# A change to a kernel

A Trainium2 kernel in raw Bass for eight cores. Each change is traced through the code before it is run; then its result is given, and at the end why.

## The inputs

From the reference program:

~~~python
kernel_name = 'mk_recurrent_d1_jaxref_1024_68e8c8'
def setup_inputs(seed: int = 0):
    np.random.seed(seed)
    _w = jnp.asarray
    def _L0_attn_setup():
        import jax, jax.numpy as jnp
        import numpy as np
        BASE = 10000.0
        NUM_HEADS = 16
        HEAD_DIM = 64
        def make_R(num_tokens, head_dim, base):
            pos = jnp.arange(num_tokens)
            rel = (pos[None, :] - pos[:, None]).astype(jnp.float32)
            pos_idx = jnp.arange(0, head_dim, 2).astype(jnp.float32)
            div_term = base ** (-pos_idx / head_dim)
            div2 = jnp.repeat(div_term, 2)
            angle_rates = rel[..., None] * div2
            even = jnp.arange(head_dim) % 2 == 0
            return jnp.where(even, jnp.sin(angle_rates), jnp.cos(angle_rates))
        key = jax.random.key(seed)
        ks = jax.random.split(key, 8)
        b, s, d_in, d_out = (4, 1024, 1024, 1024)
        h, hd = (NUM_HEADS, HEAD_DIM)
        scale = 0.02
        return {'x': jax.random.normal(ks[0], (b, s, d_in), jnp.float32), 'Wq': jax.random.normal(ks[1], (d_out, d_in), jnp.float32) * scale, 'Wk': jax.random.normal(ks[2], (d_out, d_in), jnp.float32) * scale, 'Wv': jax.random.normal(ks[3], (d_out, d_in), jnp.float32) * scale, 'Wo': jax.random.normal(ks[4], (d_out, d_out), jnp.float32) * scale, 'bo': jax.random.normal(ks[5], (d_out,), jnp.float32) * scale, 'u': jax.random.normal(ks[6], (h, hd), jnp.float32), 'v': jax.random.normal(ks[7], (h, hd), jnp.float32)}
    _L0_attn_in = _L0_attn_setup()
    def _L0_ffn_setup():
        import jax, jax.numpy as jnp
        import numpy as np
        D_MODEL, D_FF, N_EXPERTS, TOP_K = (1024, 4096, 8, 2)
        key = jax.random.key(seed)
        k0, k1, k2, k3 = jax.random.split(key, 4)
        x = jax.random.normal(k0, (2, 2048, D_MODEL), dtype=jnp.float32)
        Wg = jax.random.normal(k1, (D_MODEL, N_EXPERTS), dtype=jnp.float32) * 0.02
        W1 = jax.random.normal(k2, (N_EXPERTS, D_MODEL, D_FF), dtype=jnp.float32) * 0.02
        b1 = jnp.zeros((N_EXPERTS, D_FF), dtype=jnp.float32)
        W2 = jax.random.normal(k3, (N_EXPERTS, D_FF, D_MODEL), dtype=jnp.float32) * 0.02
        b2 = jnp.zeros((N_EXPERTS, D_MODEL), dtype=jnp.float32)
        return {'x': x, 'Wg': Wg, 'W1': W1, 'b1': b1, 'W2': W2, 'b2': b2}
    _L0_ffn_in = _L0_ffn_setup()
    _d = {
        "L0_attn_x": _L0_attn_in["x"],
        "L0_attn_Wq": _L0_attn_in["Wq"],
        "L0_attn_Wk": _L0_attn_in["Wk"],
        "L0_attn_Wv": _L0_attn_in["Wv"],
        "L0_attn_Wo": _L0_attn_in["Wo"],
        "L0_attn_bo": _L0_attn_in["bo"],
        "L0_attn_u": _L0_attn_in["u"],
        "L0_attn_v": _L0_attn_in["v"],
        "L0_ffn_Wg": _L0_ffn_in["Wg"],
        "L0_ffn_W1": _L0_ffn_in["W1"],
        "L0_ffn_b1": _L0_ffn_in["b1"],
        "L0_ffn_W2": _L0_ffn_in["W2"],
        "L0_ffn_b2": _L0_ffn_in["b2"],
    }
    _x0 = _d["L0_attn_x"]
    _d["L0_attn_x"] = jax.random.normal(jax.random.fold_in(jax.random.key(seed), 1), (16, 2048, 1024), dtype=_x0.dtype)
    del _x0
    return _d
~~~

## The kernel

This version passes the check below. Parts that the changes do not touch are left out, as marked.

~~~python
import contextlib
import numpy as np
import concourse.bass as bass
import concourse.mybir as mybir
from concourse.bass_utils import run_bass_kernel_spmd
F32 = mybir.dt.float32
BF16 = mybir.dt.bfloat16
U32 = mybir.dt.uint32
AF = mybir.ActivationFunctionType
ALU = mybir.AluOpType
AX = mybir.AxisListType
NB = 2
S = 2048
D = 1024
H = 16
HD = 64
HP = H // 2
NE = 8
DF = 4096
T = NB * S
NTT = T // 128
NDT = D // 128
EXP_BIAS = -20.0
NU = NB * HP
UPB = 8
UPU = 64
NUNIT = NU * UPU
FILL = ("K0", "Q0", "S0", "K1", "Q1", "S1", "K2", "Q2", "S2", "K3", "Q3", "S3",
        "V0", "V1", "V2", "V3", "V4", "V5", "V6", "V7")
FILL_END = (16, 32, 42, 50, 66, 76, 84, 100, 110, 118, 134, 140, 144, 152, 160, 168, 176, 184, 192, 200)
NG = len(FILL)
# ... lines 32 to 37 stand in the diff
    names = []
    for name, end in zip(FILL, FILL_END):
        if U == NU - 1 and name[0] == "V":
            continue
        before = (end if U < NU - 1 or name != "S3" else 136) - (1 if name[0] == "V" else 2)
# ... lines 43 to 45 left out
BLK = 256
RT = BLK // 128
NBLK = (2 * T + NE * (BLK - 1)) // BLK
NCH = NBLK * 4
# ... lines 50 to 62 stand in the diff
    x_d = dram("x", (T, D), F32, "ExternalInput")
    wqT_d = dram("wqT", (D, D), F32, "ExternalInput")
    wkT_d = dram("wkT", (D, D), F32, "ExternalInput")
    wvT_d = dram("wvT", (D, D), F32, "ExternalInput")
# ... lines 67 to 69 left out
    ucol_d = dram("ucol", (128, HP), F32, "ExternalInput")
    vcol_d = dram("vcol", (128, HP), F32, "ExternalInput")
    tcc_d = dram("tcc", (128, S), F32, "ExternalInput")
    tsn_d = dram("tsn", (128, S), F32, "ExternalInput")
# ... lines 74 to 80 stand in the diff
    w2_d = dram("w2", (NE, DF, D), F32, "ExternalInput")
    btab_d = dram("btab", (NE * 128, 32 + D), F32, "ExternalInput")
    out_d = dram("out", (T, D), F32, "ExternalOutput")
    wvbf_hbm = dram("wvbf_scr", (D, D), BF16, "Internal")
    w1_hbm = dram("w1_scr", (NE * 4 * 128, 8 * 1024), BF16, "Internal")
# ... lines 86 to 92 stand in the diff
        es.enter_context(nc.allow_low_precision(
            reason="bf16 matmul operands with fp32 accumulation; bf16 staging within measured tolerance"))
        def sem(name):
            return es.enter_context(nc.semaphore(name))
        d_cst_sp = sem("d_cst_sp")
        d_cst_gp = sem("d_cst_gp")
        d_wg = sem("d_wg")
        d_idn = sem("d_idn")
        d_wvbf = sem("d_wvbf")
        d_x = [sem(f"d_x{i}") for i in range(4)]
# ... lines 103 to 111 stand in the diff
        d_w1 = [sem(f"d_w1_{i}") for i in range(4)]
        d_w2 = [sem(f"d_w2_{i}") for i in range(4)]
        d_xsT = [sem("d_xsT0"), sem("d_xsT1")]
# ... lines 115 to 122 left out
        v_self = sem("v_self")
        v_cst = sem("v_cst")
# ... lines 125 to 128 left out
        v_O = sem("v_O")
        v_route = sem("v_route")
        a_self = sem("a_self")
        a_xh = sem("a_xh")
        a_xnf = sem("a_xnf")
# ... lines 134 to 138 left out
        t_gate = sem("t_gate")
        t_rank = sem("t_rank")
        t_grp = sem("t_grp")
        t_score = sem("t_score")
        t_av = sem("t_av")
        a_exp = sem("a_exp")
        v_grp = sem("v_grp")
# ... lines 146 to 151 stand in the diff
        v_y = sem("v_y")
        t_s = sem("t_s")
        a_t1 = sem("a_t1")
# ... lines 155 to 159 left out
        def sb_in(stack):
            def sb(name, shape, dt):
                return stack.enter_context(nc.sbuf_tensor(name, list(shape), dt))
            return sb
        sb = sb_in(es)
        ones1 = sb("ones1", (1, 128), BF16)
        cst = sb("cst", (128, 2), F32)
        w1c = sb("w1c", (128, NTT), F32)
        w2c = sb("w2c", (128, NTT), F32)
        pos1 = sb("pos1", (128, NTT), U32)
# ... lines 170 to 176 stand in the diff
            xnT = sb2("xnT", (128, NDT * T), BF16)
            wqT_b = sb2("wqT_b", (128, NDT * D), BF16)
            wkT_b = sb2("wkT_b", (128, NDT * D), BF16)
            wvq = [sb2(f"wvq{i}", (128, NDT * 256), BF16) for i in range(2)]
# ... lines 181 to 188 stand in the diff
            ident = sb2("ident_s", (128, 128), BF16)
            wg_f = sb2("wg_f", (128, NDT * NE), F32)
            wg_hl = sb2("wg_hl", (128, NDT * 2 * NE), BF16)
            ltri = sb2("ltri_s", (128, 128), BF16)
            ones = sb2("ones_s", (128, 128), BF16)
            rtab = sb2("rtab_s", (128, C_END), F32)
            esP1 = contextlib.ExitStack()
            with esP1:
# ... lines 197 to 205 stand in the diff
                r_lo = sbp("r_lo", (128, NTT * NE), F32)
                r_lg = sbp("r_lg", (128, NTT * NE), F32)
                r_eq = sbp("r_eq", (128, NTT * NE), F32)
                r_o1 = sbp("r_o1", (128, NTT * NE), F32)
                r_o2 = sbp("r_o2", (128, NTT * NE), F32)
                r_lg2 = sbp("r_lg2", (128, NTT * NE), F32)
                r_o = sbp("r_o", (128, (NTT + 1) * NE), BF16)
                r_pos = sbp("r_pos", (128, (NTT + 1) * NE), F32)
                r_m1 = sbp("r_m1", (128, NTT), F32)
                r_m2 = sbp("r_m2", (128, NTT), F32)
# ... lines 216 to 223 left out
                r_es = sbp("r_es", (128, NBLK), F32)
                r_es2 = sbp("r_es2", (128, NBLK), F32)
                r_same = sbp("r_same", (128, NBLK), F32)
                r_esg = sbp("r_esg", (128, NBLK), F32)
            Qbuf = [[sb2(f"Qbuf{u}_{i}", (128, S), BF16) for i in range(2)] for u in range(2)]
            vaug = [sb2(f"vaug{i}", (128, 2 * 16 * 192), BF16) for i in range(2)]
            z_sb = [sb2(f"z_sb{i}", (128, 512), BF16) for i in range(2)]
            t1c = [sb2(f"t1c{i}", (128, 512), BF16) for i in range(2)]
# ... lines 232 to 236 left out
            psA_ = [es2.enter_context(nc.psum_tensor(f"psA_{i}", [128, 512], F32)) for i in range(2)]
            psP_ = [es2.enter_context(nc.psum_tensor(f"psP_{i}", [128, 512], F32)) for i in range(2)]
# ... lines 239 to 241 left out
            psR = psA_[1][:, 0:(NTT + 1) * NE]
        es3 = contextlib.ExitStack()
        with es3:
# ... lines 245 to 254 left out
            psH = [es3.enter_context(nc.psum_tensor(f"psH{i}", [128, 512], F32)) for i in range(NPH)]
            psO = [es3.enter_context(nc.psum_tensor(f"psO{i}", [128, D], F32)) for i in range(RT)]
        es4 = contextlib.ExitStack()
        with es4:
# ... lines 259 to 272 left out
            psS = [es4.enter_context(nc.psum_tensor(f"psS{i}", [128, D], F32)) for i in range(4)]
        N_CST_SP = 6 * 16
        N_CST_GP = 8 * 16
        block = es.enter_context(nc.Block())
        @block.sync
        def _(sp):
            def x_load(g):
                if g >= 4:
                    sp.wait_ge(a_xnf, g - 3)
                sp.dma_start(out=xt[g % 4][:], in_=x_d[g * 128:(g + 1) * 128, :]).then_inc(d_x[g % 4], 16)
# ... lines 283 to 287 left out
            x_load(2)
            x_load(3)
            sp.dma_start(out=ucol[:], in_=ucol_d).then_inc(d_cst_sp, 16)
            sp.dma_start(out=vcol[:], in_=vcol_d).then_inc(d_cst_sp, 16)
# ... lines 292 to 309 stand in the diff
                qi = n % 4
# ... lines 311 to 316 stand in the diff
                    sp.wait_ge(t_f, 32 * (k - 1))
                for r in range(RT):
# ... lines 319 to 334 stand in the diff
                    xs_load(1)
                sp.wait_ge(v_ctx, 8 * (U + 1))
                sp.dma_start(out=ctx_hbm[hp * 128:(hp + 1) * 128, b * S:(b + 1) * S],
# ... lines 338 to 347 left out
            for i in range(2):
                sp.wait_ge(d_ctx[i], 16 * (NU // 2))
# ... lines 350 to 374 left out
        def _(gp):
            for w_sb_, w_d_ in ((wkT_b, wkT_d), (wqT_b, wqT_d)):
                gp.wait_ge(a_xnf, 4)
                gp.dma_start(out=w_sb_.ap().rearrange("p (dt n) -> p dt n", dt=NDT),
                             in_=w_d_.rearrange("(dt p) n -> p dt n", p=128)).then_inc(d_cst_gp, 16)
            gp.dma_start(out=tcc[:], in_=tcc_d).then_inc(d_cst_gp, 16)
            gp.dma_start(out=tsn[:], in_=tsn_d).then_inc(d_cst_gp, 16)
# ... lines 382 to 414 stand in the diff
                if k >= 2:
                    gp.wait_ge(d_xsT[k % 2], 32 * (k // 2))
                for r in range(RT):
                    gp.indirect_dma_start(out=xg[k % 2][:, r * D:(r + 1) * D], out_offset=None, in_=xn_hbm,
                                          in_offset=bass.IndirectOffsetOnAxis(ap=idxt[:, RT * k + r:RT * k + r + 1], axis=0),
                                          ).then_inc(d_xg[k % 2], 16)
            wlim = gp.to_reg(NE * 4 * 128 - 1)
            def w1_gather(c):
                k, fq = c // 4, c % 4
                if fq == 0:
# ... lines 425 to 427 left out
                    gp.indirect_dma_start(out=bt[k % 2][:], out_offset=None, in_=btab_d,
                                          in_offset=bass.IndirectOffsetOnAxis(ap=idxb[:, k:k + 1], axis=0),
# ... lines 430 to 432 left out
                gp.indirect_dma_start(out=W1r[fq][:], out_offset=None, in_=w1_hbm,
                                      in_offset=bass.IndirectOffsetOnAxis(ap=idxw[:, c:c + 1], axis=0),
                                      bounds_check=wlim, oob_is_err=False).then_inc(d_w1[fq], 16)
            def w2_gather(c):
                k, fq = c // 4, c % 4
                if k >= 1:
                    gp.wait_ge(t_s2, RT * (c - 3))
                gp.indirect_dma_start(out=W2r[fq][:], out_offset=None, in_=w2_hbm,
                                      in_offset=bass.IndirectOffsetOnAxis(ap=idxw[:, c:c + 1], axis=0),
# ... lines 442 to 451 stand in the diff
                    gp.wait_ge(t_av, NUNIT)
                w1_gather(c)
                w2_gather(c - 2)
                if c % 4 == 3 and c // 4 + 2 < NBLK:
# ... lines 456 to 460 left out
            gp.wait_ge(v_y, RT * NBLK)
            gp.wait_ge(d_ctx[0], 16 * (NU // 2))
            gp.wait_ge(d_ctx[1], 16 * (NU // 2))
            gp.dma_start(out=woT_b.ap().rearrange("p (dt n) -> p dt n", dt=NDT),
                         in_=woT_d.rearrange("(dt p) n -> p dt n", p=128)).then_inc(d_wo, 16)
            gp.wait_ge(d_ys[0], 16 * ((NBLK + 1) // 2))
            gp.wait_ge(d_ys[1], 16 * (NBLK // 2))
            for i in range(NTT):
# ... lines 469 to 471 left out
                gp.indirect_dma_start(out=y1[i % 3][:], out_offset=None, in_=ys_hbm,
                                      in_offset=bass.IndirectOffsetOnAxis(ap=pos1[:, i:i + 1], axis=0),
                                      ).then_inc(d_y1[i % 3], 16)
                gp.indirect_dma_start(out=y2[i % 3][:], out_offset=None, in_=ys_hbm,
                                      in_offset=bass.IndirectOffsetOnAxis(ap=pos2[:, i:i + 1], axis=0),
                                      ).then_inc(d_y2[i % 3], 16)
        @block.tensor
        def _(pe):
# ... lines 480 to 487 left out
            def hi_transpose(g):
                pe.wait_ge(a_xh, g + 1)
# ... lines 490 to 497 left out
            for g in range(NTT):
# ... lines 499 to 504 left out
                              wg_hl[:, dt * 16:(dt + 1) * 16], start=(dt == 0), stop=False)
                pe.wait_ge(a_lo, g + 1)
                for dt in range(NDT):
# ... lines 508 to 533 stand in the diff
                                   xnT[:, t0:t0 + 512], start=(dt == 0), stop=(dt == NDT - 1))
                    if dt == NDT - 1:
                        mm.then_inc(t_grp, 1)
                    yield 2
                    if kind == "K" and idx > 0 and dt == 3:
# ... lines 539 to 558 stand in the diff
                                       wvq[P % 2][:, dt * 256:(dt + 1) * 256],
                                       start=(dt == 0), stop=(dt == NDT - 1))
# ... lines 561 to 575 stand in the diff
            def scores(n):
                U, r = n // UPU, n % UPU
                ig, hh, jp = r // 16, (r // 8) % 2, r % 8
# ... lines 579 to 585 stand in the diff
                                   Kbuf[U % 2][hh][:, (2 * jp + s) * 128:(2 * jp + s + 1) * 128],
                                   Qbuf[U % 2][hh][:, ig * 512:(ig + 1) * 512], start=True, stop=True)
                mm.then_inc(t_score, 1)
            def attend(n):
# ... lines 590 to 594 left out
                for s in range(2):
                    jt = 2 * jp + s
                    v0 = (U % 2) * 3072 + jt * 192 + 64 * hh
# ... lines 598 to 605 stand in the diff
            scores(1)
            for U in range(NU):
                nxt = fill(U + 1) if U + 1 < NU else None
                spent = 0
                for r in range(UPU):
                    n = U * UPU + r
# ... lines 612 to 617 stand in the diff
            def s1(c):
                k = c // 4
                if c % 4 == 0:
                    pe.wait_ge(d_xsT[k % 2], 16 * RT * (k // 2 + 1))
                pe.wait_ge(d_w1[c % 4], 16 * (k + 1))
                for ft in range(8):
# ... lines 624 to 626 left out
                    for dt in range(NDT):
                        mm = pe.matmul(psH[n % NPH][:, 0:BLK],
# ... lines 629 to 631 left out
                    mm.then_inc(t_f, 1)
            def s2(c):
# ... lines 634 to 636 left out
                if c == 0:
                    pe.wait_ge(v_ctx, 8 * NU)
                if c % 4 == 0 and k > 0:
                    pe.wait_ge(v_y, RT * k)
                for rt in range(RT):
                    for ft in range(8):
                        for half in range(2):
                            mm = pe.matmul(psO[rt][:, half * 512:(half + 1) * 512],
# ... lines 645 to 658 left out
            for i in range(NTT):
# ... lines 660 to 668 left out
                for hp in range(HP):
                    for half in range(2):
                        mm = pe.matmul(psS[i % 4][:, half * 512:(half + 1) * 512],
# ... lines 672 to 676 left out
        def _(act):
            act.wait_ge(v_cst, 1)
            step = 0
            def lo_evac(g):
                act.wait_ge(t_lo, g + 1)
                if g >= 2:
                    act.wait_ge(t_gate, g - 1)
                act.activation(loT[g % 2][:], psL[g % 2], AF.Copy).then_inc(a_lo, 1)
            for g in range(NTT):
                r = rs[g % 2]
                act.wait_ge(v_stat, g + 1)
                if g >= 2:
                    act.wait_ge(a_xnf, g - 1)
                act.activation(r[:, 0:1], mv[g % 3][:, 1:2], AF.Ln, bias=cst[:, 0:1], scale=1.0).then_inc(a_self, 1)
                step += 1
                act.wait_ge(a_self, step)
                act.activation(r[:, 1:2], r[:, 0:1], AF.Exp, bias=0.0, scale=-0.5).then_inc(a_self, 1)
                step += 1
                act.wait_ge(a_self, step)
                act.activation(r[:, 2:3], mv[g % 3][:, 2:3], AF.Copy, scale=r[:, 1:2]).then_inc(a_self, 1)
# ... lines 697 to 699 left out
                if g >= 3:
                    act.wait_ge(d_xn[g % 3], 16 * (g // 3))
                    act.wait_ge(t_hi, g - 2)
                    act.wait_ge(v_xl, g - 2)
                act.activation(xh[g % 3][:], xt[g % 4][:], AF.Identity, bias=r[:, 2:3], scale=r[:, 1:2]).then_inc(a_xh, 1)
                if g >= 2:
                    act.wait_ge(v_xl, g - 1)
                act.activation(xnf[g % 2][:], xt[g % 4][:], AF.Identity, bias=r[:, 2:3],
                               scale=r[:, 1:2]).then_inc(a_xnf, 1)
# ... lines 709 to 716 stand in the diff
                    act.wait_ge(t_av, n - 2)
                act.activation(exp_sb[n % 3][:], psS_[n % 2][:], AF.Exp, bias=cst[:, 1:2]).then_inc(a_exp, 1)
            act.wait_ge(t_av, NUNIT)
            for c in range(NCH):
# ... lines 721 to 725 left out
                for ft in range(8):
# ... lines 727 to 729 left out
                    act.activation(hb[c % 3][:, ft * BLK:(ft + 1) * BLK], psH[n % NPH][:, 0:BLK], AF.Relu,
                                   bias=bt[k % 2][:, f:f + 1]).then_inc(a_h, 1)
            act.wait_ge(v_y, RT * NBLK)
            act.wait_ge(t_s2, RT * NCH)
            act.wait_ge(d_ys[0], 16 * ((NBLK + 1) // 2))
            act.wait_ge(d_ys[1], 16 * (NBLK // 2))
            act.wait_ge(d_ctx[0], 16 * (NU // 2))
            act.wait_ge(d_ctx[1], 16 * (NU // 2))
            for i in range(NTT):
# ... lines 739 to 741 left out
                act.activation(t1[i % 2][:], y1[i % 3][:], AF.Copy, scale=w1c[:, i:i + 1]).then_inc(a_t1, 1)
# ... lines 743 to 746 left out
        @block.vector
        def _(v):
            v.memset(ones1[:], 1.0)
# ... lines 750 to 756 stand in the diff
            def split_wg(step):
                wgf3 = wg_f.ap().rearrange("p (dt e) -> p dt e", e=NE)
                whl3 = wg_hl.ap().rearrange("p (dt e) -> p dt e", e=2 * NE)
# ... lines 760 to 765 left out
            def lo_part(g):
                v.wait_ge(a_xnf, g + 1)
# ... lines 768 to 773 left out
                v.tensor_tensor(xl[g % 2][:], xnf[g % 2][:], xh[g % 3][:], ALU.subtract).then_inc(v_xl, 1)
            for g in range(NTT):
# ... lines 776 to 781 left out
                if g >= 3:
                    v.wait_ge(a_xnf, g - 2)
# ... lines 784 to 864 left out
            v.tensor_tensor(cmps, r_eb.ap().unsqueeze(1).to_broadcast([128, NBLK, NE]),
                            rtab[:, C_SIO:C_IOW].rearrange("p (s e) -> p s e", e=NE), ALU.is_le).then_inc(v_self, 1)
# ... lines 867 to 869 left out
            v.tensor_tensor(e3(r_lg), r_pos[:, 0:NTT * NE].rearrange("p (t e) -> p t e", e=NE),
                            r_base.ap().unsqueeze(1).to_broadcast(SH), ALU.add).then_inc(v_self, 1)
            step += 1
            v.wait_ge(v_self, step)
            v.tensor_scalar(r_es2[:], r_es[:], float(NE - 1), None, ALU.min).then_inc(v_self, 1)
# ... lines 875 to 877 left out
            v.tensor_tensor(r_same[:, 1:NBLK], r_es2[:, 1:NBLK], r_es2[:, 0:NBLK - 1], ALU.is_equal).then_inc(v_self, 1)
# ... lines 879 to 882 left out
            v.tensor_tensor(r_lg2[:], r_o2[:], r_lg[:], ALU.mult).then_inc(v_self, 1)
            step += 1
            v.wait_ge(v_self, step)
            v.reduce_sum(r_m1[:], e3(r_lo), axis=AX.X)
            v.reduce_sum(r_m2[:], e3(r_lg2), axis=AX.X)
# ... lines 888 to 896 stand in the diff
            v.tensor_copy(idxb[:], r_es[:]).then_inc(v_route, 1)
            for i in range(3):
                v.wait_ge(d_xn[i], 16 * ((NTT - 1 - i) // 3 + 1))
            for L in range(2):
                v.memset(vaug[L].ap().rearrange("p (j c) -> p j c", c=192)[:, :, 64:128], 1.0)
            def evac(U, name):
                hp, kind, idx = U % HP, name[0], int(name[1])
                ps = psP_[0] if kind == "K" else psP_[1]
                sl = slice(idx * 512, (idx + 1) * 512)
                Kb, Qb = Kbuf[U % 2], Qbuf[U % 2]
                v.wait_ge(t_grp, pos(U, name))
                if idx == 0 and U >= 2:
                    v.wait_ge(t_score, UPU * (U - 1))
                if kind == "K":
                    v.tensor_copy(Kb[0][0:64, sl], ps[0:64, :])
                    v.tensor_copy(Kb[1][64:128, sl], ps[64:128, :]).then_inc(v_grp, 1)
                elif kind == "Q":
                    v.tensor_scalar(z_sb[idx % 2][:], ps[:], vcol[:, hp:hp + 1], None, ALU.add).then_inc(v_z, 1)
# ... lines 915 to 925 stand in the diff
                va = vaug[P % 2].ap().rearrange("p (u j c) -> p u j c", u=2, j=16)
                ps = psP_[jt % 2][:, 0:256].rearrange("p (u h c) -> p u h c", u=2, h=2)
                v.wait_ge(t_grp, count)
                if jt == 0 and P >= 2:
                    v.wait_ge(t_av, UPU * (2 * P - 2))
                v.tensor_copy(va[:, :, jt, 0:64], ps[:, :, 0, :])
                v.tensor_copy(va[:, :, jt, 128:192], ps[:, :, 1, :]).then_inc(v_grp, 1)
            def drain(U, name):
                if name[0] == "V":
# ... lines 935 to 949 stand in the diff
                        continue
                    B = m // UPB
                    BU, hh, ig = B // 8, B % 2, (B % 8) // 2
                    o, oc = 64 * hh, 64 * (1 - hh)
                    if part == 0:
                        v.wait_ge(t_av, m + 1)
# ... lines 956 to 959 left out
                    else:
# ... lines 961 to 963 left out
                        v.tensor_tensor(ctx_buf[BU % 2][o:o + 64, ig * 512:(ig + 1) * 512],
                                        psA_[B % 2][o:o + 64, :], rec[o:o + 64, :], ALU.mult).then_inc(v_ctx, 1)
            v.wait_ge(a_exp, NUNIT)
            v.wait_ge(t_av, NUNIT)
            for k in range(NBLK):
# ... lines 969 to 971 left out
                for rt in range(RT):
                    v.wait_ge(t_s2, RT * (4 * k + 3) + rt + 1)
                    v.tensor_tensor(ysb[k % 2][:, rt * D:(rt + 1) * D], psO[rt][:], bt[k % 2][:, 32:32 + D],
                                    ALU.add).then_inc(v_y, 1)
# ... lines 976 to 1006 left out
def host_prep(inputs):
# ... lines 1008 to 1018 left out
    consts = {
# ... lines 1020 to 1025 left out
    ucol = np.zeros((128, HP), np.float32)
    vcol = np.zeros((128, HP), np.float32)
# ... lines 1028 to 1039 left out
    consts["tcc"] = f(np.tile(cos_t, (4, 1)))
# ... lines 1041 to 1051 left out
    rtab = np.zeros((128, C_END), np.float32)
    rtab[:, C_KEY:C_THR] = np.tile(8.0 - np.arange(NE), NTT)[None]
    rtab[:, C_THR:C_TRI] = np.tile(BLK * np.arange(KB), NE)[None]
    rtab[:, C_TRI:C_SIO] = np.tril(np.ones((NE, NE))).reshape(1, -1)
# ... lines 1056 to 1064 stand in the diff
def kernel(**inputs):
    import ml_dtypes
    consts, xs = host_prep(inputs)
# ... lines 1068 to 1073 stand in the diff
    res = run_bass_kernel_spmd(nc, in_maps, core_ids=list(range(8)))
    outs = [r["out"].reshape(NB, S, D) for r in res.results]
    return np.concatenate(outs, 0)
~~~

## The check

Each version is built for the chip and then run in the instruction-level simulator with its race detector on. The run must end, and the outputs must be finite and agree with the reference within bounds. A version can fail by a data race, a semaphore race, a deadlock, NaN or inf, wrong values, a read of memory that it has not written, or a refusal by the build. The simulator fills memory that was never written with NaN and refuses most reads of bytes that still belong to an earlier tile.

## Change 1, to the kernel above

~~~diff
--- before.py
+++ after.py
@@ -32,6 +32,10 @@
 FILL_UNITS = 58
 def pos(U, name):
     return 8 + U * NG + FILL.index(name) + 1
+def vpos(U, name):
+    return 4 + (U - 1) * NG + FILL.index(name) + 1
+def apos(name):
+    return 8 + [f for f in FILL if f[0] != "S"].index(name) + 1
 def target(U, r):
     return min(FILL_END[-1] if U < NU - 1 else 136, FILL_END[-1] * (r + 1) // FILL_UNITS)
 def done_in(U, r):
@@ -50,13 +54,17 @@
 NPH = 8 - 2 * RT
 KB = -(-T // BLK)
 XROWS = NBLK * BLK
+NSL = XROWS // 128
+HOT = 128 + 2 * NSL
+WV_AT = 24
 C_KEY = 0
 C_THR = C_KEY + NTT * NE
 C_TRI = C_THR + NE * KB
 C_SIO = C_TRI + NE * NE
 C_IOW = C_SIO + NBLK * NE
 C_IOB = C_IOW + NCH
-C_END = C_IOB + NBLK
+C_TT = C_IOB + NBLK
+C_END = C_TT + NTT
 def build(nc):
     def dram(name, shape, dt, kind):
         return nc.dram_tensor(name, list(shape), dt, kind=kind).ap()
@@ -74,7 +82,7 @@
     pab_d = dram("pab", (64, S), F32, "ExternalInput")
     ident_d = dram("ident", (128, 128), BF16, "ExternalInput")
     ltri_d = dram("ltri", (128, 128), BF16, "ExternalInput")
-    tokid_d = dram("tokid", (128, NTT), U32, "ExternalInput")
+    iota_d = dram("iota", (128, 128), BF16, "ExternalInput")
     rtab_d = dram("rtab", (128, C_END), F32, "ExternalInput")
     wg_d = dram("wg", (D, NE), F32, "ExternalInput")
     w1_d = dram("w1", (NE, D, DF), F32, "ExternalInput")
@@ -86,7 +94,6 @@
     w2_hbm = dram("w2_scr", (NE * 4 * 128, 8 * 1024), BF16, "Internal")
     xn_hbm = dram("xn_scr", (T, D), BF16, "Internal")
     ctx_hbm = dram("ctx_scr", (D, T), BF16, "Internal")
-    tok_hbm = dram("tok_scr", (XROWS, 1), U32, "Internal")
     ys_hbm = dram("ys_scr", (XROWS, D), BF16, "Internal")
     es = contextlib.ExitStack()
     with es:
@@ -103,9 +110,6 @@
         d_xn = [sem(f"d_xn{i}") for i in range(3)]
         d_wv = [sem("d_wv0"), sem("d_wv1")]
         d_ctx = [sem("d_ctx0"), sem("d_ctx1")]
-        d_fill = sem("d_fill")
-        d_sc = sem("d_sc")
-        d_tok = sem("d_tok")
         d_xg = [sem("d_xg0"), sem("d_xg1")]
         d_cv = [sem(f"d_cv{i}") for i in range(8)]
         d_bt = [sem("d_bt0"), sem("d_bt1")]
@@ -146,6 +150,12 @@
         v_z = sem("v_z")
         v_qs = sem("v_qs")
         v_ctx = sem("v_ctx")
+        a_grp = sem("a_grp")
+        a_z = sem("a_z")
+        v_dec = sem("v_dec")
+        v_hot = sem("v_hot")
+        t_inv = sem("t_inv")
+        v_idx = sem("v_idx")
         t_f = sem("t_f")
         t_s2 = sem("t_s2")
         a_h = sem("a_h")
@@ -170,7 +180,7 @@
         pos2 = sb("pos2", (128, NTT), U32)
         idxw = sb("idxw", (128, NCH), U32)
         idxb = sb("idxb", (128, NBLK), U32)
-        idxt = sb("idxt", (128, XROWS // 128), U32)
+        idxt = sb("idxt", (128, NSL), U32)
         es2 = contextlib.ExitStack()
         with es2:
             sb2 = sb_in(es2)
@@ -181,8 +191,9 @@
             tcc = sb2("tcc_s", (128, S), BF16)
             tsn = sb2("tsn_s", (128, S), BF16)
             Kbuf = [[sb2(f"Kbuf{u}_{i}", (128, S), BF16) for i in range(2)] for u in range(2)]
-            ztok = sb2("ztok", (128, XROWS // 128), U32)
-            tokid = sb2("tokid_s", (128, NTT), U32)
+            iota = sb2("iota_s", (128, 128), BF16)
+            rowf = sb2("rowf", (128, 2 * NSL), F32)
+            slot = [sb2(f"slot{i}", (128, 2 * NTT), F32) for i in range(3)]
             ucol = sb2("ucol_s", (128, HP), F32)
             vcol = sb2("vcol_s", (128, HP), F32)
             pswap = sb2("pswap_s", (128, 128), BF16)
@@ -197,9 +208,10 @@
                 sbp = sb_in(esP1)
                 xt = [sbp(f"xt{i}", (128, D), F32) for i in range(4)]
                 xnf = [sbp(f"xnf{i}", (128, D), F32) for i in range(2)]
-                xh = [sbp(f"xh{i}", (128, D), BF16) for i in range(3)]
                 xl = [sbp(f"xl{i}", (128, D), BF16) for i in range(2)]
                 loT = [sbp(f"loT{i}", (128, NDT * 128), BF16) for i in range(2)]
+                xh = [sbp(f"xh{i}", (128, D), BF16) for i in range(3)]
+                sbp("gap", (128, 2240), F32)
                 bnst = sbp("bnst", (128, 12), F32)
                 mv = [sbp(f"mv{i}", (128, 4), F32) for i in range(3)]
                 rs = [sbp(f"rs{i}", (128, 4), F32) for i in range(2)]
@@ -292,18 +304,7 @@
             sp.dma_start(out=pswap[:], in_=pswap_d).then_inc(d_cst_sp, 16)
             sp.dma_start(out=ltri[:], in_=ltri_d).then_inc(d_cst_sp, 16)
             sp.dma_start(out=rtab[:], in_=rtab_d).then_inc(d_cst_sp, 16)
-            sp.dma_start(out=tokid[:], in_=tokid_d).then_inc(d_cst_sp, 16)
-            for g in range(NTT):
-                sp.wait_ge(a_xh, g + 1)
-                sp.dma_start(out=xn_hbm[g * 128:(g + 1) * 128, :], in_=xh[g % 3][:]).then_inc(d_xn[g % 3], 16)
-                if g + 4 < NTT:
-                    x_load(g + 4)
-            sp.wait_ge(v_cst, 1)
-            sp.dma_start(out=tok_hbm.rearrange("(p r) o -> p (r o)", p=128), in_=ztok[:]).then_inc(d_fill, 16)
-            sp.wait_ge(d_wvbf, 16)
-            for i in range(3):
-                sp.wait_ge(d_xn[i], 16 * ((NTT - 1 - i) // 3 + 1))
-            sp.wait_ge(t_gate, NTT)
+            sp.dma_start(out=iota[:], in_=iota_d).then_inc(d_cst_sp, 16)
             def wv_load(n):
                 if n >= 2:
                     sp.wait_ge(t_grp, pos(2 * (n - 2), "V7"))
@@ -311,6 +312,15 @@
                 sp.dma_start(out=wvq[n % 2].ap().rearrange("p (dt n) -> p dt n", dt=NDT),
                              in_=wvbf_hbm.rearrange("(dt p) n -> p dt n", p=128)[:, :, qi * 256:(qi + 1) * 256],
                              ).then_inc(d_wv[n % 2], 16)
+            for g in range(NTT):
+                if g == WV_AT:
+                    sp.wait_ge(d_wvbf, 16)
+                    wv_load(0)
+                    wv_load(1)
+                sp.wait_ge(a_xh, g + 1)
+                sp.dma_start(out=xn_hbm[g * 128:(g + 1) * 128, :], in_=xh[g % 3][:]).then_inc(d_xn[g % 3], 16)
+                if g + 4 < NTT:
+                    x_load(g + 4)
             def xs_load(k):
                 sp.wait_ge(d_xg[k % 2], 32 * (k // 2 + 1))
                 if k >= 2:
@@ -319,16 +329,10 @@
                     sp.dma_start_transpose(
                         out=xsT[k % 2].ap().rearrange("p (dt t) -> p dt t", dt=NDT)[:, :, r * 128:(r + 1) * 128],
                         in_=xg[k % 2][:, r * D:(r + 1) * D]).then_inc(d_xsT[k % 2], 16)
-            wv_load(0)
-            wv_load(1)
             for U in range(NU):
                 b, hp = U // HP, U % HP
                 if U % 2 == 0 and U // 2 + 2 < NU // 2:
                     wv_load(U // 2 + 2)
-                if U == 10:
-                    sp.wait_ge(d_sc, 16 * 2 * NTT)
-                    sp.dma_start(out=idxt[:], in_=tok_hbm.rearrange("(r p) o -> p (r o)", p=128),
-                                 allow_slow_non_contiguous=True).then_inc(d_tok, 16)
                 if U == NU - 1:
                     sp.wait_ge(v_qs, 4 * NU)
                     xs_load(0)
@@ -382,33 +386,21 @@
             for u in range(2):
                 gp.dma_start(out=Kbuf[u][0][64:128, :], in_=pab_d).then_inc(d_cst_gp, 16)
                 gp.dma_start(out=Kbuf[u][1][0:64, :], in_=pab_d).then_inc(d_cst_gp, 16)
-            gp.wait_ge(a_xnf, 20)
+            gp.wait_ge(a_xnf, 12)
             gp.dma_start(out=wvbf_hbm, in_=wvT_d).then_inc(d_wvbf, 16)
-            def scatter(g):
-                gp.indirect_dma_start(out=tok_hbm, out_offset=bass.IndirectOffsetOnAxis(ap=pos1[:, g:g + 1], axis=0),
-                                      in_=tokid[:, g:g + 1], in_offset=None).then_inc(d_sc, 16)
-                gp.indirect_dma_start(out=tok_hbm, out_offset=bass.IndirectOffsetOnAxis(ap=pos2[:, g:g + 1], axis=0),
-                                      in_=tokid[:, g:g + 1], in_offset=None).then_inc(d_sc, 16)
             gp.wait_ge(a_xnf, NTT - 4)
             for n in range(NE * 4):
                 e, fq = n // 4, n % 4
-                if n == 4:
-                    gp.wait_ge(d_fill, 16)
-                    gp.wait_ge(v_route, 1)
                 if n >= 4:
                     gp.wait_ge(d_cv[(2 * n) % 8], 16 * (n // 4))
                 gp.dma_start(out=w1_hbm[n * 128:(n + 1) * 128, :].rearrange("p (dt f) -> p dt f", dt=NDT),
                              in_=w1_d[e].rearrange("(dt p) f -> p dt f", p=128)[:, :, fq * 1024:(fq + 1) * 1024],
                              ).then_inc(d_cv[(2 * n) % 8], 16)
-                if 4 <= n < 20:
-                    scatter(2 * (n - 4))
                 if n >= 4:
                     gp.wait_ge(d_cv[(2 * n + 1) % 8], 16 * (n // 4))
                 gp.dma_start(out=w2_hbm[n * 128:(n + 1) * 128, :].rearrange("p (ft d) -> p ft d", ft=8),
                              in_=w2_d[e].rearrange("(ft p) d -> p ft d", p=128)[:, fq * 8:(fq + 1) * 8, :],
                              ).then_inc(d_cv[(2 * n + 1) % 8], 16)
-                if 4 <= n < 20:
-                    scatter(2 * (n - 4) + 1)
             for i in range(8):
                 gp.wait_ge(d_cv[i], 16 * NE)
             def x_gather(k):
@@ -442,10 +434,10 @@
                                       bounds_check=wlim, oob_is_err=False).then_inc(d_w2[fq], 16)
             gp.wait_ge(t_grp, pos(NU - 1, "S3"))
             gp.wait_ge(t_score, UPU * (NU - 1))
-            gp.wait_ge(d_tok, 16)
-            x_gather(0)
             w1_gather(0)
             w1_gather(1)
+            gp.wait_ge(v_idx, 1)
+            x_gather(0)
             x_gather(1)
             for c in range(2, NCH):
                 if c == 4:
@@ -508,26 +500,21 @@
                     mm = pe.matmul(psG[:, g * 16:(g + 1) * 16], loT[g % 2][:, dt * 128:(dt + 1) * 128],
                                    wg_hl[:, dt * 16:(dt + 1) * 16], start=False, stop=(dt == NDT - 1))
                 mm.then_inc(t_gate, 1)
-            pe.wait_ge(d_cst_sp, N_CST_SP)
-            pe.wait_ge(v_O, 1)
-            pe.matmul(psR.rearrange("p (t e) -> p t e", e=NE), ones[:],
-                      r_o[:, NTT * NE:(NTT + 1) * NE].unsqueeze(1).to_broadcast([128, NTT + 1, NE]),
-                      start=True, stop=False)
-            for t in range(NTT):
-                pe.matmul(psR[:, (t + 1) * NE:(NTT + 1) * NE].rearrange("p (t e) -> p t e", e=NE), ones[:],
-                          r_o[:, t * NE:(t + 1) * NE].unsqueeze(1).to_broadcast([128, NTT - t, NE]),
-                          start=False, stop=False)
-            mm = pe.matmul(psR, ltri[:], r_o[:], start=False, stop=True)
-            mm.then_inc(t_rank, 1)
-            pe.wait_ge(d_cst_gp, N_CST_GP)
+            def wait_evac(U, name):
+                if U > 0 or (U == 0 and name[0] == "S"):
+                    pe.wait_ge(v_grp, vpos(U, name) if U > 0 else int(name[1]) + 1)
+                elif U == 0:
+                    pe.wait_ge(a_grp, apos(name))
+                else:
+                    pe.wait_ge(a_grp, int(name[1]) + 1)
             def project(kind, U, idx):
                 b, hp = U // HP, U % HP
                 w_b = wkT_b if kind == "K" else wqT_b
                 ps = psP_[0] if kind == "K" else psP_[1]
                 if kind == "K":
-                    pe.wait_ge(v_grp, pos(U, f"K{idx - 1}") if idx > 0 else pos(U - 1, "V6"))
+                    wait_evac(U, f"K{idx - 1}") if idx > 0 else wait_evac(U - 1, "V6")
                 else:
-                    pe.wait_ge(v_grp, pos(U, f"S{idx - 1}") if idx > 0 else pos(U - 1, "V7"))
+                    wait_evac(U, f"S{idx - 1}") if idx > 0 else wait_evac(U - 1, "V7")
                 for dt in range(NDT):
                     t0 = dt * T + b * S + idx * 512
                     mm = pe.matmul(ps[:], w_b[:, dt * D + hp * 128: dt * D + (hp + 1) * 128],
@@ -539,20 +526,24 @@
                         swap(U, idx - 1)
                         yield 2
             def swap(U, idx):
-                pe.wait_ge(v_z, 4 * U + idx + 1)
-                pe.wait_ge(v_grp, pos(U, f"Q{idx}"))
+                if U > 0:
+                    pe.wait_ge(v_z, 4 * (U - 1) + idx + 1)
+                else:
+                    pe.wait_ge(a_z, idx + 1)
+                wait_evac(U, f"Q{idx}")
                 pe.matmul(psP_[1][:], pswap[:], z_sb[idx % 2][:], start=True, stop=True).then_inc(t_grp, 1)
-            def value(P, half, prev):
+            def value(P, half):
                 if half == 0:
                     pe.wait_ge(d_wv[P % 2], 16 * (P // 2 + 1))
                 b = P // (HP // 2)
+                U = 2 * P - 1 + half
                 for i in range(8):
                     jt = 8 * half + i
                     ps = psP_[i % 2]
-                    if prev > 0:
-                        pe.wait_ge(v_grp, prev if i == 0 else prev + 1 + i)
-                    elif i >= 2:
-                        pe.wait_ge(v_grp, i - 1)
+                    if i >= 2:
+                        wait_evac(U, f"V{i - 2}")
+                    elif U >= 0:
+                        wait_evac(U, "K3" if i == 0 else "S3")
                     for dt in range(NDT):
                         t0 = dt * T + b * S + jt * 128
                         mm = pe.matmul(ps[:, 0:256], xnT[:, t0:t0 + 128],
@@ -561,15 +552,15 @@
                         if dt == NDT - 1:
                             mm.then_inc(t_grp, 1)
                         yield 1
-                        if i == 0 and dt == 3 and prev > 0:
-                            swap(2 * P - 1 + half, 3)
+                        if i == 0 and dt == 3 and U >= 0:
+                            swap(U, 3)
                             yield 2
             def fill(U):
                 for idx in range(4):
                     yield from project("K", U, idx)
                     yield from project("Q", U, idx)
                 if U < NU - 1:
-                    yield from value((U + 1) // 2, (U + 1) % 2, pos(U, "K3"))
+                    yield from value((U + 1) // 2, (U + 1) % 2)
                 else:
                     swap(U, 3)
                     yield 2
@@ -579,7 +570,7 @@
                 if n >= 2:
                     pe.wait_ge(a_exp, n - 1)
                 if r == 0:
-                    pe.wait_ge(v_grp, pos(U, "V7") if U < NU - 1 else pos(U, "S3"))
+                    wait_evac(U, "V7" if U < NU - 1 else "S3")
                     pe.wait_ge(v_qs, 4 * (U + 1))
                 for s in range(2):
                     mm = pe.matmul(psS_[n % 2][:, s * 512:(s + 1) * 512],
@@ -598,8 +589,27 @@
                     mm = pe.matmul(psA_[B % 2][:], vaug[(U // 2) % 2][:, v0:v0 + 128],
                                    exp_sb[n % 3][:, s * 512:(s + 1) * 512], start=(jt == 0), stop=(jt == 15))
                 mm.then_inc(t_av, 1)
-            for _ in value(0, 0, 0):
+            def invert(r):
+                pe.wait_ge(v_hot, r + 1)
+                for e in range(4 * r, 4 * r + 4):
+                    o = (e % 16) * HOT
+                    mm = pe.matmul(psP_[0][:, 0:2 * NSL], vaug[0][:, o:o + 128], vaug[0][:, o + 128:o + HOT],
+                                   start=(e == 0), stop=(e == 2 * NTT - 1))
+                mm.then_inc(t_inv, 1)
+            for _ in value(0, 0):
                 pass
+            pe.wait_ge(d_cst_sp, N_CST_SP)
+            pe.wait_ge(v_O, 1)
+            pe.matmul(psR.rearrange("p (t e) -> p t e", e=NE), ones[:],
+                      r_o[:, NTT * NE:(NTT + 1) * NE].unsqueeze(1).to_broadcast([128, NTT + 1, NE]),
+                      start=True, stop=False)
+            for t in range(NTT):
+                pe.matmul(psR[:, (t + 1) * NE:(NTT + 1) * NE].rearrange("p (t e) -> p t e", e=NE), ones[:],
+                          r_o[:, t * NE:(t + 1) * NE].unsqueeze(1).to_broadcast([128, NTT - t, NE]),
+                          start=False, stop=False)
+            mm = pe.matmul(psR, ltri[:], r_o[:], start=False, stop=True)
+            mm.then_inc(t_rank, 1)
+            pe.wait_ge(d_cst_gp, N_CST_GP)
             for _ in fill(0):
                 pass
             scores(0)
@@ -612,6 +622,8 @@
                     if n + 2 < NUNIT:
                         scores(n + 2)
                     attend(n)
+                    if U == NU - 1 and r < 2 * NTT // 4:
+                        invert(r)
                     while nxt is not None and spent < target(U + 1, r):
                         spent += next(nxt)
             pe.wait_ge(a_exp, NUNIT)
@@ -709,8 +721,38 @@
                 if g >= 1:
                     lo_evac(g - 1)
             lo_evac(NTT - 1)
+            def evac_v0(jt, count):
+                va = vaug[0].ap().rearrange("p (u j c) -> p u j c", u=2, j=16)
+                ps = psP_[jt % 2][:, 0:256].rearrange("p (u h c) -> p u h c", u=2, h=2)
+                act.wait_ge(t_grp, count)
+                act.activation(va[:, :, jt, 0:64], ps[:, :, 0, :], AF.Copy)
+                act.activation(va[:, :, jt, 128:192], ps[:, :, 1, :], AF.Copy).then_inc(a_grp, 1)
+            act.wait_ge(t_gate, NTT)
+            act.wait_ge(d_cst_sp, N_CST_SP)
+            for i in range(8):
+                evac_v0(i, i + 1)
             act.wait_ge(v_dif, 1)
             act.activation(r_ex[:], r_d[:], AF.Exp).then_inc(a_ex, 1)
+            for i in range(3):
+                act.wait_ge(d_xn[i], 16 * ((NTT - 1 - i) // 3 + 1))
+            for name in FILL:
+                kind, idx = name[0], int(name[1])
+                sl = slice(idx * 512, (idx + 1) * 512)
+                if kind == "K":
+                    act.wait_ge(t_grp, pos(0, name))
+                    act.activation(Kbuf[0][0][0:64, sl], psP_[0][0:64, :], AF.Copy)
+                    act.activation(Kbuf[0][1][64:128, sl], psP_[0][64:128, :], AF.Copy).then_inc(a_grp, 1)
+                elif kind == "Q":
+                    act.wait_ge(t_grp, pos(0, name))
+                    if idx >= 2:
+                        act.wait_ge(v_grp, idx - 1)
+                        act.wait_ge(t_grp, pos(0, f"S{idx - 2}"))
+                    act.activation(z_sb[idx % 2][:], psP_[1][:], AF.Identity, bias=vcol[:, 0:1]).then_inc(a_z, 1)
+                    act.activation(Qbuf[0][0][0:64, sl], psP_[1][0:64, :], AF.Identity, bias=ucol[0:64, 0:1])
+                    act.activation(Qbuf[0][1][64:128, sl], psP_[1][64:128, :], AF.Identity,
+                                   bias=ucol[64:128, 0:1]).then_inc(a_grp, 1)
+                elif kind == "V":
+                    evac_v0(8 + idx, pos(0, name))
             for n in range(NUNIT):
                 act.wait_ge(t_score, n + 1)
                 if n >= 3:
@@ -750,7 +792,6 @@
             v.memset(ones[:], 1.0)
             v.memset(cst[:, 0:1], 1e-5)
             v.memset(cst[:, 1:2], EXP_BIAS)
-            v.memset(ztok[:], 0)
             v.memset(r_o[:, NTT * NE:(NTT + 1) * NE], 0.0).then_inc(v_cst, 1)
             v.wait_ge(v_cst, 1)
             step = 0
@@ -888,9 +929,11 @@
             v.scalar_tensor_tensor(r_cmp[:, 0:NCH].rearrange("p (s f) -> p s f", f=4),
                                    r_esg.ap().unsqueeze(2).to_broadcast([128, NBLK, 4]), 512.0,
                                    rtab[:, C_IOW:C_IOB].rearrange("p (s f) -> p s f", f=4), ALU.mult, ALU.add)
-            v.scalar_tensor_tensor(r_es[:], r_es2[:], 128.0, rtab[:, C_IOB:C_END], ALU.mult, ALU.add).then_inc(v_self, 1)
-            step += 1
-            v.wait_ge(v_self, step)
+            v.scalar_tensor_tensor(r_es[:], r_es2[:], 128.0, rtab[:, C_IOB:C_TT], ALU.mult, ALU.add).then_inc(v_self, 1)
+            step += 1
+            v.wait_ge(v_self, step)
+            v.tensor_copy(slot[0][:, 0:NTT], r_m1[:])
+            v.tensor_copy(slot[0][:, NTT:2 * NTT], r_m2[:])
             v.tensor_copy(pos1[:], r_m1[:])
             v.tensor_copy(pos2[:], r_m2[:])
             v.tensor_copy(idxw[:], r_cmp[:, 0:NCH])
@@ -915,11 +958,11 @@
                     v.tensor_scalar(Qb[0][0:64, sl], ps[0:64, :], ucol[0:64, hp:hp + 1], None, ALU.add)
                     v.tensor_scalar(Qb[1][64:128, sl], ps[64:128, :], ucol[64:128, hp:hp + 1], None,
                                     ALU.add).then_inc(v_grp, 1)
-                    v.wait_ge(v_z, 4 * U + idx + 1)
+                    v.wait_ge(v_z, 4 * (U - 1) + idx + 1)
                     v.tensor_tensor(t1c[idx % 2][:], z_sb[idx % 2][:], tcc[:, sl], ALU.mult)
                 else:
                     v.tensor_tensor(t2s[:], ps[:], tsn[:, sl], ALU.mult).then_inc(v_grp, 1)
-                    v.wait_ge(v_grp, pos(U, name))
+                    v.wait_ge(v_grp, vpos(U, name) if U > 0 else idx + 1)
                     v.tensor_tensor(Qb[0][64:128, sl], t1c[idx % 2][0:64, :], t2s[0:64, :], ALU.add)
                     v.tensor_tensor(Qb[1][0:64, sl], t1c[idx % 2][64:128, :], t2s[64:128, :], ALU.add).then_inc(v_qs, 1)
             def evac_v(P, jt, count):
@@ -935,15 +978,56 @@
                     evac_v((U + 1) // 2, 8 * ((U + 1) % 2) + int(name[1]), pos(U, name))
                 else:
                     evac(U, name)
-            for i in range(8):
-                evac_v(0, i, i + 1)
-            for name in FILL:
-                drain(0, name)
+            for idx in range(4):
+                v.wait_ge(a_z, idx + 1)
+                if idx > 0:
+                    v.wait_ge(v_qs, idx)
+                v.tensor_tensor(t1c[idx % 2][:], z_sb[idx % 2][:], tcc[:, idx * 512:(idx + 1) * 512], ALU.mult)
+                evac(0, f"S{idx}")
+            def decode(step):
+                v.tensor_scalar(slot[2][:], slot[0][:], 1.0 / 128.0, -127.0 / 256.0, ALU.mult, ALU.add).then_inc(v_self, 1)
+                v.wait_ge(v_self, step + 1)
+                v.tensor_scalar(slot[1][:], slot[2][:], 8388608.0, None, ALU.add).then_inc(v_self, 1)
+                v.wait_ge(v_self, step + 2)
+                v.tensor_scalar(slot[2][:], slot[1][:], -8388608.0, None, ALU.add).then_inc(v_self, 1)
+                v.wait_ge(v_self, step + 3)
+                v.scalar_tensor_tensor(slot[1][:], slot[2][:], -128.0, slot[0][:], ALU.mult, ALU.add).then_inc(v_dec, 1)
+                return step + 3
+            def one_hot(r):
+                v.wait_ge(v_dec, 1)
+                if r == 0:
+                    v.wait_ge(t_av, UPU * (NU - 2))
+                if r >= 4:
+                    v.wait_ge(t_inv, r - 3)
+                for e in range(4 * r, 4 * r + 4):
+                    o = (e % 16) * HOT
+                    g = e % NTT
+                    v.tensor_scalar(vaug[0][:, o:o + 128], iota[:], slot[1][:, e:e + 1], None, ALU.is_equal)
+                    v.tensor_scalar(vaug[0][:, o + 128:o + 128 + NSL], iota[:, 0:NSL], slot[2][:, e:e + 1],
+                                    rtab[:, C_TT + g:C_TT + g + 1], ALU.is_equal, ALU.mult)
+                    oh = v.tensor_scalar(vaug[0][:, o + 128 + NSL:o + HOT], iota[:, 0:NSL], slot[2][:, e:e + 1],
+                                         rtab[:, C_IOB:C_IOB + 1], ALU.is_equal, ALU.mult)
+                oh.then_inc(v_hot, 1)
+            def row_list(step):
+                v.wait_ge(t_inv, 2 * NTT // 4)
+                v.tensor_copy(rowf[:], psP_[0][:, 0:2 * NSL]).then_inc(v_self, 1)
+                v.wait_ge(v_self, step + 1)
+                v.scalar_tensor_tensor(rowf[:, 0:NSL], rowf[:, 0:NSL], 128.0, rowf[:, NSL:2 * NSL],
+                                       ALU.mult, ALU.add).then_inc(v_self, 1)
+                v.wait_ge(v_self, step + 2)
+                v.tensor_copy(idxt[:], rowf[:, 0:NSL]).then_inc(v_idx, 1)
+                return step + 2
             for n in range(NUNIT + 4):
                 U, r = n // UPU, n % UPU
                 if U + 1 < NU:
                     for name in done_in(U + 1, r):
                         drain(U + 1, name)
+                if U == NU - 1 and r == 0:
+                    step = decode(step)
+                if U == NU - 1 and r < 2 * NTT // 4:
+                    one_hot(r)
+                if U == NU - 1 and r == 2 * NTT // 4 + 1:
+                    step = row_list(step)
                 for part in range(3):
                     m = n - 1 - part
                     if m < 0 or m % UPB != UPB - 1 or m >= NUNIT:
@@ -1056,9 +1140,9 @@
     rtab[:, C_SIO:C_IOW] = np.repeat(np.arange(NBLK), NE)[None]
     p = np.arange(128)[:, None]
     rtab[:, C_IOW:C_IOB] = np.tile(128 * np.arange(4), NBLK)[None] + p
-    rtab[:, C_IOB:C_END] = p
+    rtab[:, C_IOB:C_TT] = p
+    rtab[:, C_TT:C_END] = np.arange(NTT)[None]
     consts["rtab"] = f(rtab)
-    consts["tokid"] = f((128 * np.arange(NTT)[None] + p).astype(np.uint32))
     x = np.asarray(inputs["L0_attn_x"], np.float32)
     xs = [f(x[i * NB:(i + 1) * NB].reshape(T, D)) for i in range(8)]
     return consts, xs
@@ -1068,6 +1152,7 @@
     consts["ident"] = np.eye(128).astype(ml_dtypes.bfloat16)
     consts["pswap"] = np.eye(128)[np.arange(128) ^ 32].astype(ml_dtypes.bfloat16)
     consts["ltri"] = np.triu(np.ones((128, 128)), 1).astype(ml_dtypes.bfloat16)
+    consts["iota"] = np.tile(np.arange(128), (128, 1)).astype(ml_dtypes.bfloat16)
     nc = bass.Bass("TRN2", target_bir_lowering=False)
     build(nc)
     in_maps = [dict(consts, x=x) for x in xs]
~~~

### Trace

1. The diff in order.
   - Constants: `vpos`, `apos`, NSL, HOT, WV_AT, C_TT.
   - DRAM: `tokid_d` becomes `iota_d`; `tok_hbm` goes.
   - Semaphores: d_fill, d_sc, d_tok go; a_grp, a_z, v_dec, v_hot, t_inv, v_idx come.
   - SBUF: iota, rowf and slot replace ztok and tokid; xh moves and "gap" is added.
   - Sync: the xn stores now hold `wv_load(0)` and `wv_load(1)` at g=24; the token read is gone.
   - GpSimd: scatters go; `x_gather(0)` waits v_idx.
   - Tensor: `wait_evac`; `value(0, 0)` before the rank matmuls; `invert`.
   - Scalar: unit 0's K, Q, V evacuation.
   - Vector: slot copies, unit 0's S only, `decode`, `one_hot`, `row_list`.
   - Host: C_TT columns and iota.

2. Numbers: NTT=32, NBLK=(8192+2040)//256=39, XROWS=9984, NSL=78, HOT=284, NU=16. Sixteen one-hot slots take 16*284=4544 columns of vaug[0]'s 6144. The invert output takes 156 columns of psP_[0], inside one bank. The iota values up to 127 and partition numbers up to 127 are exact in bf16.

3. Do the new counts match? v_grp gets 4 increments from unit 0 (S0 to S3), then 20 per unit, so `4 + (U - 1) * NG + index + 1` is right: vpos(1,"K0")=5. a_grp gets 8 from the first `evac_v0` loop, then K0, Q0, K1 and on, so apos("K0")=9 and apos("V7")=24. For U=-1, V6 is 7. v_z starts in unit 1, hence `4 * (U - 1)`; a_z serves unit 0. The constant-load count stays 6*16, since iota replaces tokid. All agree.

4. Can unit 0 deadlock or overwrite? `swap(0, 0)` waits a_z>=1 and a_grp>=apos("Q0")=10, both from Scalar, which waits t_grp 10. S0 is evacuated by Vector after t_grp 11; Q1 waits v_grp>=1. Scalar's Q2 waits v_grp>=1 and t_grp pos(0,"S0") before reusing z_sb[0], so both readers are done. In `value(0, 1)`, V0 waits K3's evacuation and V1 waits S3's. The chain moves forward.

5. Does Scalar's early writing hit phase-1 data? Buffers after esP1 reuse its space. In bytes from esP1's base: xt 0-16384, xnf to 24576, xl to 28672, loT to 32768, xh to 38912, gap to 47872. Qbuf takes 0-16384, vaug[0] 16384-28672, vaug[1] to 40960, z_sb to 43008, t1c to 45056. So vaug[0] covers xnf and xl only, and Scalar waits `t_gate, NTT`, which follows a_lo, t_lo and v_xl for every tile. z_sb lies in the gap, clear of the routing tables still in use. The ones columns 64:128 are disjoint from Scalar's columns. Closed.

6. `value(0, 0)` writes psP_ while routing reads psG. The line placing psG is left out; psR is in psA_[1]. No verdict can rest on it.

7. Sync waits d_wvbf at g=24. GpSimd issues that DMA after a_xnf>=12, and x tiles up to 27 are already requested. No cycle. The growth of phase-2 SBUF is about 1.3 KiB; the gap grows only phase 1. The total cannot be formed from what is printed.

8. The last unit: `one_hot(0)` waits t_av>=896, so attends of units up to 13, the last users of vaug[0], are done; units 14 and 15 use vaug[1]. `one_hot(4)` waits t_inv>=1 before reusing slots 0 to 3. `invert(15)` comes at n=975 and `row_list` at n=977 waits t_inv 16. Vector's part 0 at n=968 needs t_av 968, and the matmul queue then needs only v_hot 8, already given. Scores of unit 15 waited vpos(15,"S3"), so psP_[0] is free. No deadlock.

9. GpSimd's `w1_gather(0)` precedes the v_idx wait and reads idxw. t_score>=960 follows v_qs, which Vector raises after the idxw copy. x_gather reads idxt after v_idx. es3's layout is left out, so overlap of its early loads with iota, slot or rtab cannot be settled.

10. Is `decode` arithmetically right? It needs q=floor(s/128) for s=128q+f. First: slot[2]=s/128-127/256, exact in fp32. For q=5, f=0 it is 4.504; adding 8388608 gives a number above 2^23, where spacing is 1, so 8388613, and subtracting gives 5. For q=77, f=127 it is 77.496, giving 77. For q=0, f=0 it is -0.496: the sum is 8388607.504, below 2^23, where fp32 spacing is 0.5. The neighbours are 8388607.5 and 8388608, so it rounds to 8388607.5 and the subtraction leaves -0.5, not 0.

11. How far does that reach? f=31: 0.2422-0.4961=-0.2539, nearer -0.5. f=32: -0.2461, giving 0. So positions 0 to 31 decode to -0.5. The Trainium skill (VectorE) gives the compute as fp32, and slot[1] is an F32 tile, so nothing keeps extra bits. With -0.5, slot[1]=64+s and `iota[:, 0:NSL]` is_equal -0.5 is false everywhere: both rhs blocks are zero.

12. Are positions 0 to 31 in use? ltri is strictly upper, so ranks start at 0; the tail block of r_o is set to 0 in the printed memset. The base lines are left out, but pos1 indexes ys_hbm's 0-based rows, and expert 0's base is naturally 0 with about 1024 tokens. The 32 entries of idxt column 0 then come out 0, and xn row 0 is gathered for them. Routing reads ys rows 0 to 31 for tokens that belong there, so about 31 tokens per core get an expert output computed from token 0. The values are finite.

13. Size: an expert output is about 0.6 per element before its weight near one half, so for those tokens the weighted sum of the experts errs by some tenths in every element; that is under 1% of tokens. An elementwise bound would catch it; a loose overall norm might not. Synchronisation closes where printed, so the forecast is wrong values from `decode`.

Verdict before the run: it gives wrong values (chance of passing: 23 in 100).

### Result

The version passed the check.

## Why change 1 passed

A near version failed with a data race:

~~~text
RaceCondition: Single-core race (core 0)
WRITE(t2s) without proper synchronization with prior op READ(t2s) which is DVE instruction #248, but this WRITE is only synchronized with DVE instructions through #247.
Prior Instruction I-36603 : DVE TensorTensor out=[dt.bfloat16@Qbuf0_0_set+131072:[[2048, 64], [1, 512]]] in=[dt.bfloat16@t1c0_set:[[512, 64], [1, 512]], dt.float32@t2s_set:[[512, 64], [1, 512]]] op=AluOpType.add 
Current Instruction I-36608 : DVE TensorTensor out=[dt.float32@t2s_set:[[512, 128], [1, 512]]] in=[dt.float32@psP_1_set:[[512, 128], [1, 512]], dt.bfloat16@tsn_s_set+512:[[2048, 128], [1, 512]]] op=AluOpType.mult  update:S[v_grp]++1
~~~

From that version to this one:

~~~diff
--- before.py
+++ after.py
@@ -981,4 +981,6 @@
             for idx in range(4):
                 v.wait_ge(a_z, idx + 1)
+                if idx > 0:
+                    v.wait_ge(v_qs, idx)
                 v.tensor_tensor(t1c[idx % 2][:], z_sb[idx % 2][:], tcc[:, idx * 512:(idx + 1) * 512], ALU.mult)
                 evac(0, f"S{idx}")
~~~

The change could most easily have broken at unit 0's S evacuation on Vector. `t2s` is one buffer: `evac` writes it from `ps[:]`, then two adds read it, and only the second add raises `v_qs`. The near version raced there. Its message pairs the first add of one trip (writing `Qbuf0_0`, reading `t1c0` and `t2s`, DVE #248) with the next trip's multiply into `t2s`. That multiply was ordered only through #247, likely the earlier `t2s` multiply, awaited by `v.wait_ge(v_grp, vpos(U, name) if U > 0 else idx + 1)`. The added `v.wait_ge(v_qs, idx)` waits for the second add of the trip before. Being later on Vector's strict FIFO queue, that add covers the first.

Before the change, and still in units 1 to 15, the Q branch waits on `v_z`, raised by a Vector `tensor_scalar` issued after the previous adds. Unit 0's z now comes from Scalar under `a_z`, so that protection went.

The rule comes from the message: a write after a read on Vector needs a wait or an explicit drain that covers the read. The Trainium skill on VectorE states the like for a read after a write, which the drain between operations does not make safe.

The other printed counts close. The `decode` rounding of steps 10 and 11 stands on the printed lines. That positions 0 to 31 are in use rests on base lines that are left out; if they are, the check did not catch the error, likely because the affected tokens stay within its bounds.

On a chip. No chip run of this version is shown, and a pass in the simulator leaves that open.

The trace in hindsight. Step 13 went wrong: "so the forecast is wrong values from `decode`". Steps 10 and 11 recount correctly: for position 0, 8388607.504 rounds to 8388607.5, leaving -0.5. That the check's bounds would reject at most 32 of 4096 tokens per core, each with one expert's term wrong, was assumed. Step 13 itself said a loose norm might not, yet the verdict gave 23 in 100. The passing version contains those `decode` lines.

No step visited Vector's reuse of `t2s` in `for idx in range(4):`. Step 4 covered only `z_sb` and the cross-engine chain. Listing each `wait_ge` between one trip's adds and the next trip's `v.tensor_tensor(t2s[:], ps[:], tsn[:, sl], ALU.mult)` would have shown `v.wait_ge(v_qs, idx)` as the line that matters.

Step 8 also miscounts: `attend(967)` follows `invert(6)`, which needs `v_hot` 7, not 8. `one_hot(8)` has been issued by then, so the conclusion holds. Step 3's 20 increments of `v_grp` per unit hold for units 1 to 14; unit 15 has no V and gives 12, which no printed wait counts past.

To carry over. When a change moves the producer of a semaphore to another engine, check which same-engine buffer reuse the old wait also ordered, and find the new wait that covers it. A numeric slip confined to few rows predicts a failed check only if its size is set against the bounds.
